# A change to a kernel

A Trainium2 kernel in raw Bass. Each change is traced through the code before it is run; then its result is given, and at the end why.

## The inputs

From the reference program:

~~~python
kernel_name = 'mk_macaron_d1_jaxref_r4_b3d023'
~~~

The reference program's inputs, by name, type and shape:

~~~text
L0_attn_x: float32 [2, 4096, 256]
L0_attn_Wk: float32 [256, 256]
L0_attn_bk: float32 [256]
L0_attn_Wv: float32 [256, 256]
L0_attn_bv: float32 [256]
L0_attn_ln_g: float32 [256]
L0_attn_ln_b: float32 [256]
L0_attn_Wo: float32 [256, 256]
L0_attn_bo: float32 [256]
L0_ffn_W_r: float32 [256, 256]
L0_ffn_W_k: float32 [256, 256]
L0_ffn_W_v: float32 [256, 256]
L0_ffn_mu_r: float32 [256]
L0_ffn_mu_k: float32 [256]
~~~

## The kernel

This version passes the check below. Parts that the changes do not touch are left out, as marked.

~~~python
from contextlib import ExitStack
import concourse.bass as bass
from concourse import mybir
F32 = mybir.dt.float32
F32R = mybir.dt.float32r
BF16 = mybir.dt.bfloat16
I32 = mybir.dt.int32
ALU = mybir.AluOpType
ACT = mybir.ActivationFunctionType
P = 128
LN_EPS = 1e-5
NORM_EPS = 1e-12
STAT = 6
def need(engine, semaphore, count):
    if isinstance(count, int) and count <= 0:
        return
    engine.wait_ge(semaphore, count)
def rounds(engine, n, peel, body):
    def has(first, left):
        return lambda b, d: (b + d >= 0 or not first) and b + d < 2 * (left + 1)
    body(0, has(True, peel))
    with engine.Fori(1, n - peel) as j:
        body(j, has(False, peel))
    for left in reversed(range(peel)):
        body(n - 1 - left, has(False, left))
def at(j, b, d):
    return j + (b + d) // 2, (b + d) % 2
def macaron(nc, x, w_kv, w_o, w_r, w_k, w_v, b_kv, b_o, columns, out):
    B, L, D = x.shape
    FC = D // P
    NT = L // P
    Q = D // 4
    CT = 4
    CW = CT * P
    NJ = NT // CT
    NP = NT // 2
    NS = B * NJ
    MS = B * NP
    assert B == 2 and D == 2 * P and L % CW == 0
    with ExitStack() as ctx:
        def sb(name, shape, dt=F32):
            return ctx.enter_context(nc.sbuf_tensor(name, shape, dt))
        def sem(name):
            return ctx.enter_context(nc.semaphore(name))
# ... lines 45 to 61 left out
        after = sb("after", [P, P])
# ... lines 63 to 102 left out
        bhalf = sb("bhalf", [P, 2, 2, 4, Q])
        rhalf = sb("rhalf", [P, 2, 2, 4, Q])
        bound = kact[:, :, :].rearrange("p b (t n) -> p b t n", n=D)
        ret = sb("ret", [P, 2, 2, D])
        normed = sb("normed", [P, 2, D])
        normedT = sb("normedT", [P, FC, 2 * P])
        bank = [ctx.enter_context(nc.psum_tensor(f"bank{i}", [P, 2, 512], F32)) for i in range(4)]
# ... lines 110 to 117 left out
        def tiles(tile, n):
            return res[:, bass.ds(tile * D, n * D)].rearrange("p (t n) -> p t n", n=D)
        def rows(dram, b, j, n):
            return dram[b, bass.ds(j * (n * P), n * P), :].rearrange("(t p) n -> p t n", p=P)
        consts_in = sem("consts_in")
        late_consts_in = sem("late_consts_in")
# ... lines 124 to 131 left out
        FFN_SEMS = ["st_done", "stats_done", "var_done", "rstd_done", "xn_done", "T_done", "carry_done", "xnT_done",
# ... lines 133 to 136 left out
        MEM_SEMS = ["st_done", "mv_done", "var_done", "std_done", "rstd_done", "scales_done", "xn_done", "T_done", "xnT_done",
                    "res_done", "K_done", "V_done", "ksq_done", "khalf_done", "ksum_done", "knorm_done", "kmax_done",
                    "kinv_done", "khat_done", "normed_done", "nT_done", "normedT_done", "O_done", "x_done"]
        m = {n: sem(f"m_{n}") for n in MEM_SEMS}
        def for_tiles(name):
            return [sem(f"m_{name}{i}_done") for i in range(2)]
        bprod_done, bhalf_done, bound_done = for_tiles("bprod"), for_tiles("bhalf"), for_tiles("bound")
        rprod_done, rhalf_done, ret_done = for_tiles("rprod"), for_tiles("rhalf"), for_tiles("ret")
        upto_done, after_done = for_tiles("upto"), for_tiles("after")
        def capped(count):
            return min(count, MS) if isinstance(count, int) else count
        def x_ready(engine, stage, b, j):
            if stage == 0:
                engine.wait_ge(x_in[b], 16 * (j + 1))
            else:
                engine.wait_ge(m["x_done"], MS)
        block = ctx.enter_context(nc.Block())
        def sum_up(engine, first, then, half_done, count, done):
            for o, a, b, op in first:
                last = engine.tensor_tensor(o, a, b, op)
            last.then_inc(half_done, 1)
            engine.wait_ge(half_done, count)
            for o, a, b, op in then:
                last = engine.tensor_tensor(o, a, b, op)
            last.then_inc(done, 1)
        def bind_sum(engine, j, b, i):
            s = 2 * j + b
            engine.wait_ge(bprod_done[i], s + 1)
            need(engine, after_done[i], s - 1)
            p, ha, hq = bprod[:, i, :, :], bhalf[:, i, 0, :, :], bhalf[:, i, 1, :, :]
            out4 = bound[:, b, i, :].rearrange("p (c n) -> p c n", n=Q)
            sum_up(engine,
                   [(ha[:, 0:3:2, :], p[:, 0:3:2, :], p[:, 5:8:2, :], ALU.subtract),
                    (ha[:, 1:4:2, :], p[:, 1:4:2, :], p[:, 4:7:2, :], ALU.add),
                    (hq[:, 0:3:2, :], p[:, 10:14:3, :], p[:, 15:7:-7, :], ALU.add),
                    (hq[:, 1:4:2, :], p[:, 11:13:1, :], p[:, 14:8:-5, :], ALU.subtract)],
                   [(out4[:, 0:1, :], ha[:, 0:1, :], hq[:, 0:1, :], ALU.subtract),
                    (out4[:, 1:4, :], ha[:, 1:4, :], hq[:, 1:4, :], ALU.add)],
                   bhalf_done[i], s + 1, bound_done[i])
        def ret_sum(engine, j, b, i):
            s = 2 * j + b
            engine.wait_ge(rprod_done[i], s + 1)
            need(engine, m["normed_done"], s - 1)
            p, ha, hq = rprod[:, i, :, :], rhalf[:, i, 0, :, :], rhalf[:, i, 1, :, :]
            out4 = ret[:, b, i, :].rearrange("p (c n) -> p c n", n=Q)
            sum_up(engine,
                   [(ha[:, 0:1, :], p[:, 0:1, :], p[:, 5:6, :], ALU.add),
                    (ha[:, 1:4, :], p[:, 4:13:4, :], p[:, 1:4, :], ALU.subtract),
                    (hq[:, 0:1, :], p[:, 10:11, :], p[:, 15:16, :], ALU.add),
                    (hq[:, 1:4:2, :], p[:, 14:8:-5, :], p[:, 11:5:-5, :], ALU.subtract),
                    (hq[:, 2:3, :], p[:, 7:8, :], p[:, 13:14, :], ALU.subtract)],
                   [(out4, ha, hq, ALU.add)],
                   rhalf_done[i], s + 1, ret_done[i])
        @block.sync
        def _(sp):
            def load_x(b, j):
                sp.dma_start(tiles(b * NT + j * CT, CT), rows(x, b, j, CT)).then_inc(x_in[b], 16)
            load_x(0, 0)
            for i, w in enumerate((w_k, w_r, w_v)):
                sp.dma_start(wffn[:, i, :, :], w.rearrange("(f p) n -> p f n", p=P)).then_inc(consts_in, 16)
            sp.dma_start(cols[:, :], columns).then_inc(consts_in, 16)
            load_x(1, 0)
            for dst, src in ((wkv[:, :, :], w_kv.rearrange("(f p) n -> p f n", p=P)),
                             (wo[:, :, :], w_o.rearrange("(f p) n -> p f n", p=P)),
                             (bias[:, 0:2 * D], b_kv.partition_broadcast(P)),
                             (bias[:, 2 * D:], b_o.partition_broadcast(P))):
                sp.dma_start(dst, src).then_inc(late_consts_in, 16)
            with sp.Fori(1, NJ) as j:
                for b in range(2):
                    sp.wait_ge(x_in[b], 16 * j)
                    load_x(b, j)
            done = ffn_sems[1]["res_done"]
            with sp.Fori(0, NJ) as j:
                for b in range(2):
                    sp.wait_ge(done, 2 * j + b + 1)
                    sp.dma_start(rows(out, b, j, CT), tiles(b * NT + j * CT, CT)).then_inc(x_out[b], 16)
            for b in range(2):
                sp.wait_ge(x_out[b], 16 * NJ)
        @block.vector
        def _(dve):
            own_steps = 0
            def own(instruction):
                nonlocal own_steps
                own_steps += 1
                instruction.then_inc(setup, 1)
                dve.wait_ge(setup, own_steps)
            def prepare_ffn():
                dve.wait_ge(consts_in, 16 * 4)
                own(nc.vector.tensor_scalar(wffn[:, 2, :, :], wffn[:, 2, :, :], 0.5, None, ALU.mult))
                own(nc.vector.tensor_copy(wffn_hi[:, :, :, :], wffn[:, :, :, :]))
                nc.vector.tensor_tensor(wffn_lo[:, :, :, :], wffn[:, :, :, :], wffn_hi[:, :, :, :].bitcast(F32),
                                        ALU.subtract).then_inc(weights_ready, 1)
            def prepare_memory():
# ... lines 230 to 233 left out
                dve.wait_ge(lnb_folded, 2)
                own(nc.vector.tensor_tensor(bias[:, 2 * D:], v_tok[:, 0, :], bias[:, 2 * D:], ALU.add))
                for f in range(FC):
                    nc.vector.tensor_scalar(wo[:, f, :], wo[:, f, :], lng[:, f:f + 1], None, ALU.mult)
# ... lines 238 to 246 left out
            def ffn(stage):
# ... lines 248 to 254 left out
                def aggregate(j, b):
                    for i in range(CT):
                        last = nc.vector.bn_aggr(mv[:, b, i, :], st[:, b, i, :])
                    last.then_inc(e["stats_done"], 1)
                def normalize(j, b):
                    s = 2 * j + b
                    dve.wait_ge(e["rstd_done"], s + 1)
                    need(dve, e["T_done"], s - 1)
                    t = tiles(b * NT + j * CT, CT)
                    for i in range(CT):
                        last = nc.vector.tensor_scalar(xn[:, b, i, :], t[:, i, :], mv[:, b, i, 0:1], rstd[:, b, i:i + 1],
                                                       ALU.subtract, ALU.mult)
                    last.then_inc(e["xn_done"], 1)
                def difference(j, b):
# ... lines 269 to 271 left out
                    nc.vector.tensor_tensor(diff[:, :, :], xnT[:, b, :, 1:CW + 1], xnT[:, b, :, 0:CW],
                                            ALU.subtract).then_inc(e["diff_done"], 1)
                def mix(j, b, dst, mu, read, done):
                    s = 2 * j + b
                    dve.wait_ge(e["diff_done"], s + 1)
                    for semaphore in read:
                        need(dve, e[semaphore], s)
                    for f in range(FC):
                        last = nc.vector.scalar_tensor_tensor(dst[:, f, :], diff[:, f, :], mu[:, f:f + 1],
                                                              xnT[:, b, f, 0:CW], ALU.mult, ALU.add)
                    last.then_inc(e[done], 1)
                def square_low(j, b, o):
                    s = 2 * j + b
                    dve.wait_ge(e["kacthi_done"], 2 * s + o + 1)
                    nc.vector.tensor_tensor(kact_lo[:, o, :], kact[:, o, :], kact_hi[:, o, :].bitcast(F32),
                                            ALU.subtract).then_inc(e["kactlo_done"], 1)
# ... lines 288 to 293 left out
                def mix_key(j, b):
                    mix(j, b, xk, muk, ["xkhi_done", "xklo_done"], "xk_done")
                def mix_receptance(j, b):
                    mix(j, b, xr, mur, ["xrhi_done", "xrlo_done"], "xr_done")
                def own_wait(s):
                    dve.wait_ge(e["st_done"], s + 1)
                    nc.vector.memset(spare[:, :], 0.0)
# ... lines 301 to 312 left out
                def body(j, has):
                    for b in range(2):
                        nj, nb = at(j, b, 1)
                        ahead, last = has(b, 1), not has(b, 2)
                        if has(b, -1):
                            gating(*at(j, b, -1))
                        if not last:
                            stats(j + 1, b)
                        if ahead:
                            difference(nj, nb)
                        square_low(j, b, 0)
                        if not last:
                            own_wait(2 * j + b + 2)
                            aggregate(j + 1, b)
                        if ahead:
                            mix_key(nj, nb)
                        square_low(j, b, 1)
                        if ahead:
                            mix_receptance(nj, nb)
                        if not last:
                            normalize(j + 1, b)
                rounds(dve, NJ, 1, body)
                gating(NJ - 1, 1)
            def mem():
                def ln_stats(r, ret_at, res_at):
                    q = (ret_at or res_at)[1]
                    need(dve, m["res_done"], capped(r - 1))
                    need(dve, m["normed_done"], r - 5)
                    if ret_at is not None:
                        pj, pb = ret_at
                        for i in range(2):
                            dve.wait_ge(ret_done[i], r - 3)
                            last = nc.vector.bn_stats(n_st[:, q, i, :], ret[:, pb, i, :])
                    if res_at is not None:
                        jj, bb = res_at
                        t = tiles(bb * NT + jj * 2, 2)
                        for i in range(2):
                            last = nc.vector.bn_stats(n_st[:, q, 2 + i, :], t[:, i, :])
                    last.then_inc(m["st_done"], 1)
                def ln_variance(r, ret_at, res_at):
                    q = (ret_at or res_at)[1]
                    lo, hi = (0 if ret_at is not None else 2), (4 if res_at is not None else 2)
                    for i in range(lo, hi):
                        last = nc.vector.bn_aggr(n_mv[:, q, i, :], n_st[:, q, i, :])
                    last.then_inc(m["mv_done"], 1)
                    dve.wait_ge(m["mv_done"], r + 1)
                    pj = ret_at[0] if ret_at is not None else 0
                    nc.vector.tensor_tensor(n_var[:, q, lo:hi], n_mv[:, q, lo:hi, 1],
                                            eps4[:, bass.ds(pj, 1), lo:hi].rearrange("p j i -> p (j i)"), ALU.add).then_inc(m["var_done"], 1)
                def ln_scales(r, ret_at, res_at):
                    q = (ret_at or res_at)[1]
                    lo, hi = (0 if ret_at is not None else 2), (4 if res_at is not None else 2)
                    dve.wait_ge(m["std_done"], r + 1)
                    nc.vector.reciprocal(n_rstd[:, q, lo:hi], n_std[:, q, lo:hi]).then_inc(m["rstd_done"], 1)
                    dve.wait_ge(m["rstd_done"], r + 1)
                    if res_at is not None:
                        nc.vector.tensor_scalar(n_gain[:, q, :], n_rstd[:, q, 2:4], 1.0, None, ALU.add)
                    nc.vector.scalar_tensor_tensor(n_shift[:, q, lo:hi], n_mv[:, q, lo:hi, 0], -1.0, n_rstd[:, q, lo:hi],
                                                   ALU.mult, ALU.mult).then_inc(m["scales_done"], 1)
                def key_max(j, b):
                    dve.wait_ge(m["knorm_done"], 2 * j + b + 1)
                    nc.vector.tensor_scalar(knorm[:, :, :], knorm[:, :, :], NORM_EPS, None, ALU.max).then_inc(m["kmax_done"], 1)
                def key_inverse(j, b):
                    s = 2 * j + b
                    dve.wait_ge(m["kmax_done"], s + 1)
                    need(dve, m["khat_done"], s)
                    nc.vector.reciprocal(kinv[:, :, :], knorm[:, :, :]).then_inc(m["kinv_done"], 1)
                def key_unit(j, b):
                    s = 2 * j + b
                    dve.wait_ge(m["kinv_done"], s + 1)
                    dve.wait_ge(m["ksq_done"], s + 1)
                    need(dve, rprod_done[1], s - 1)
                    nc.vector.tensor_tensor(khat[:, b, :, :].rearrange("p t (c n) -> p t c n", n=Q),
                                            keys[b].rearrange("p t (c n) -> p t c n", n=Q),
                                            kinv[:, :, :].unsqueeze(2).to_broadcast([P, 2, 4, Q]), ALU.mult).then_inc(m["khat_done"], 1)
                def all_products(dst, b, i, of, done):
                    nc.vector.tensor_tensor(
                        dst[:, i, :, :].rearrange("p (a b) n -> p a b n", a=4),
                        of.rearrange("p (a n) -> p a n", n=Q).unsqueeze(2).to_broadcast([P, 4, 4, Q]),
                        khat[:, b, i, :].rearrange("p (b n) -> p b n", n=Q).unsqueeze(1).to_broadcast([P, 4, 4, Q]),
                        ALU.mult).then_inc(done, 1)
                def bind(j, b, i):
                    s = 2 * j + b
                    dve.wait_ge(m["khat_done"], s + 1)
                    dve.wait_ge(m["V_done"], s + 1)
                    need(dve, bound_done[i], s)
                    all_products(bprod, b, i, values[b][:, i, :], bprod_done[i])
                def retrieve(j, b, i):
                    s = 2 * j + b
                    need(dve, ret_done[i], s)
                    dve.wait_ge(upto_done[i], s + 1)
                    all_products(rprod, b, i, memory[b], rprod_done[i])
                def residual(j, b):
                    s = 2 * j + b
                    dve.wait_ge(m["O_done"], s + 1)
                    dve.wait_ge(m["res_done"], s + 1)
                    t = tiles(b * NT + j * 2, 2)
                    nc.vector.tensor_tensor(t, o_bank, t, ALU.add).then_inc(m["x_done"], 1)
                dve.wait_ge(ffn_sems[0]["res_done"], NS)
                for r in range(3):
                    where = None, (r // 2, r % 2)
                    ln_stats(r, *where)
                    dve.wait_ge(m["st_done"], r + 1)
                    ln_variance(r, *where)
                    ln_scales(r, *where)
                key_max(0, 0)
                key_inverse(0, 0)
                key_unit(0, 0)
                bind(0, 0, 0)
                bind(0, 0, 1)
                def body(j, has):
                    for b in range(2):
                        s = 2 * j + b
                        ahead = has(b, 1)
                        if ahead:
                            key_max(*at(j, b, 1))
                        retrieve(j, b, 0)
                        if ahead:
                            key_inverse(*at(j, b, 1))
                            key_unit(*at(j, b, 1))
                            bind(*at(j, b, 1), 0)
                        where = at(j, b, -1) if has(b, -1) else None, at(j, b, 3) if has(b, 3) else None
                        ln_stats(s + 3, *where)
                        dve.wait_ge(m["st_done"], s + 4)
                        if ahead:
                            bind(*at(j, b, 1), 1)
                        ln_variance(s + 3, *where)
                        ret_sum(nc.vector, j, b, 0)
                        ln_scales(s + 3, *where)
                        retrieve(j, b, 1)
                        if has(b, -2):
                            residual(*at(j, b, -2))
                rounds(dve, NP, 2, body)
                where = (NP - 1, 1), None
                ln_stats(MS + 3, *where)
                dve.wait_ge(m["st_done"], MS + 4)
                residual(NP - 1, 0)
                ln_variance(MS + 3, *where)
                ln_scales(MS + 3, *where)
                residual(NP - 1, 1)
            ffn(0)
            mem()
            ffn(1)
        @block.scalar
        def _(act):
            def ffn(stage):
                e = ffn_sems[stage]
                def evict_xT(j, b, first):
                    s = 2 * j + b
                    act.wait_ge(e["T_done"], s + 1)
                    need(act, e["xr_done"], s - 1)
                    if not first:
                        nc.scalar.copy(xnT[:, b, :, 0:1], xnT[:, b, :, CW:CW + 1]).then_inc(e["carry_done"], 1)
                        act.wait_ge(e["carry_done"], s - 1)
                    nc.scalar.copy(xnT[:, b, :, 1:CW + 1], xT_ps).then_inc(e["xnT_done"], 1)
                def key_high(j, b):
                    s = 2 * j + b
                    act.wait_ge(e["xk_done"], s + 1)
                    need(act, e["k_done"], 2 * s)
                    nc.scalar.copy(xk_hi[:, :, :], xk[:, :, :]).then_inc(e["xkhi_done"], 1)
                def receptance_high(j, b):
                    s = 2 * j + b
                    act.wait_ge(e["xr_done"], s + 1)
                    need(act, e["r_done"], s)
                    nc.scalar.copy(xr_hi[:, :, :], xr[:, :, :]).then_inc(e["xrhi_done"], 1)
                def key_activation(j, b, o):
                    s = 2 * j + b
                    act.wait_ge(e["k_done"], 2 * s + o + 1)
                    need(act, e["kactlo_done"], 2 * s)
                    nc.scalar.activation(relu_k[:, o, :], k_ps[:, o, :], ACT.Relu).then_inc(e["relu_done"], 1)
                    act.wait_ge(e["relu_done"], 2 * s + o + 1)
                    nc.scalar.activation(kact[:, o, :], relu_k[:, o, :], ACT.Square).then_inc(e["kact_done"], 1)
                    act.wait_ge(e["kact_done"], 2 * s + o + 1)
                    need(act, e["v_done"], s)
                    nc.scalar.copy(kact_hi[:, o, :], kact[:, o, :]).then_inc(e["kacthi_done"], 1)
                def sigmoid(j, b):
                    s = 2 * j + b
                    act.wait_ge(e["r_done"], s + 1)
                    need(act, e["gated_done"], s)
                    nc.scalar.activation(gate, r_tok, ACT.Sigmoid).then_inc(e["gate_done"], 1)
                if stage == 0:
                    act.wait_ge(consts_pool, POOL_CONSTS)
                else:
                    act.wait_ge(shift_zeroed, 1)
                evict_xT(0, 0, True)
                key_high(0, 0)
                receptance_high(0, 0)
                def body(j, has):
                    for b in range(2):
                        nj, nb = at(j, b, 1)
                        ahead = has(b, 1)
                        if ahead:
                            evict_xT(nj, nb, not has(b, -1))
                        key_activation(j, b, 0)
                        key_activation(j, b, 1)
                        if ahead:
                            key_high(nj, nb)
                        sigmoid(j, b)
                        if ahead:
                            receptance_high(nj, nb)
                rounds(act, NJ, 1, body)
            def mem():
                def std(r, q, lo, hi):
                    act.wait_ge(m["var_done"], r + 1)
                    nc.scalar.activation(n_std[:, q, lo:hi], n_var[:, q, lo:hi], ACT.Sqrt).then_inc(m["std_done"], 1)
                def normalize(j, b):
                    s = 2 * j + b
                    act.wait_ge(m["scales_done"], s + 1)
                    need(act, m["T_done"], s)
                    t = tiles(b * NT + j * 2, 2)
                    for i in range(2):
                        last = nc.scalar.activation(m_xn[:, i, :], t[:, i, :], ACT.Identity, bias=n_shift[:, b, 2 + i:3 + i],
                                                    scale=n_rstd[:, b, 2 + i:3 + i])
                    last.then_inc(m["xn_done"], 1)
                def add_normalized(j, b):
                    t = tiles(b * NT + j * 2, 2)
                    for i in range(2):
                        last = nc.scalar.activation(t[:, i, :], t[:, i, :], ACT.Identity, bias=n_shift[:, b, 2 + i:3 + i],
                                                    scale=n_gain[:, b, i:i + 1])
                    last.then_inc(m["res_done"], 1)
                def evict_xT(j, b):
                    s = 2 * j + b
                    act.wait_ge(m["T_done"], s + 1)
                    need(act, m["V_done"], s)
                    nc.scalar.copy(m_xnT[:, :, :], t_bank).then_inc(m["xnT_done"], 1)
                def key_square(j, b):
                    s = 2 * j + b
                    act.wait_ge(m["K_done"], s + 1)
                    need(act, m["ksum_done"], s)
                    nc.scalar.activation(ksq[:, :, :], keys[b], ACT.Square).then_inc(m["ksq_done"], 1)
                def key_norm(j, b):
                    s = 2 * j + b
                    act.wait_ge(m["ksum_done"], s + 1)
                    need(act, m["kinv_done"], s)
                    nc.scalar.activation(knorm[:, :, :], ksum[:, :, 0:Q], ACT.Sqrt).then_inc(m["knorm_done"], 1)
                def ret_normalize(j, b):
                    s = 2 * j + b
                    act.wait_ge(m["scales_done"], s + 5)
                    need(act, m["nT_done"], s)
                    for i in range(2):
                        last = nc.scalar.activation(normed[:, i, :], ret[:, b, i, :], ACT.Identity, bias=n_shift[:, b, i:i + 1],
                                                    scale=n_rstd[:, b, i:i + 1])
                    last.then_inc(m["normed_done"], 1)
                def evict_nT(j, b):
                    s = 2 * j + b
                    act.wait_ge(m["nT_done"], s + 1)
                    need(act, m["O_done"], s)
                    nc.scalar.copy(normedT[:, :, :], t_bank).then_inc(m["normedT_done"], 1)
                std(0, 0, 2, 4)
                normalize(0, 0)
                evict_xT(0, 0)
                add_normalized(0, 0)
                std(1, 1, 2, 4)
                normalize(0, 1)
                key_square(0, 0)
                evict_xT(0, 1)
                key_norm(0, 0)
                add_normalized(0, 1)
                key_square(0, 1)
                std(2, 0, 2, 4)
                normalize(1, 0)
                def body(j, has):
                    for b in range(2):
                        behind = has(b, -2)
                        if has(b, 1):
                            key_norm(*at(j, b, 1))
                        if has(b, 2):
                            evict_xT(j + 1, b)
                        if behind:
                            ret_normalize(j - 1, b)
                        if has(b, 2):
                            add_normalized(j + 1, b)
                        if behind:
                            evict_nT(j - 1, b)
                        if has(b, 2):
                            key_square(j + 1, b)
                        std(2 * j + b + 3, 1 - b, 0 if has(b, -1) else 2, 4 if has(b, 3) else 2)
                        if has(b, 3):
                            normalize(*at(j, b, 3))
                rounds(act, NP, 2, body)
                ret_normalize(NP - 1, 0)
                evict_nT(NP - 1, 0)
                std(MS + 3, 1, 0, 2)
                ret_normalize(NP - 1, 1)
                evict_nT(NP - 1, 1)
            ffn(0)
            mem()
            ffn(1)
        @block.gpsimd
        def _(pool):
            def prepare():
                nc.gpsimd.memset(ident[:, :], 0.0)
                nc.gpsimd.memset(upto[:, :], 1.0)
                nc.gpsimd.memset(after[:, :], 1.0)
                nc.gpsimd.memset(zeros[:, :], 0.0)
                nc.gpsimd.memset(xnT[:, :, :, 0:1], 0.0)
                nc.gpsimd.memset(minus_half[:, :], -0.5)
                nc.gpsimd.memset(eps_tile[:, :], LN_EPS)
                nc.gpsimd.iota(pos[:, :], pattern=[[P, NT]], base=1, channel_multiplier=1).then_inc(consts_pool, 1)
                pool.wait_ge(consts_pool, 1)
                nc.gpsimd.affine_select(out=ident[:, :], in_=ident[:, :], compare_op=ALU.not_equal, fill=1.0,
                                        base=0, pattern=[[-1, P]], channel_multiplier=1)
                nc.gpsimd.affine_select(out=upto[:, :], in_=upto[:, :], compare_op=ALU.is_ge, fill=0.0,
                                        base=0, pattern=[[1, P]], channel_multiplier=-1)
                nc.gpsimd.affine_select(out=after[:, :], in_=after[:, :], compare_op=ALU.is_gt, fill=0.0,
                                        base=0, pattern=[[-1, P]], channel_multiplier=1).then_inc(consts_pool, 1)
            prepare()
            def ffn(stage):
                e = ffn_sems[stage]
                def inverse_std(j, b):
                    s = 2 * j + b
                    pool.wait_ge(e["stats_done"], s + 1)
                    nc.gpsimd.tensor_tensor(rstd[:, b, :], mv[:, b, :, 1], eps_tile[:, :], ALU.add).then_inc(e["var_done"], 1)
                    pool.wait_ge(e["var_done"], s + 1)
                    nc.gpsimd.tensor_tensor(rstd[:, b, :], rstd[:, b, :], minus_half[:, :], ALU.pow).then_inc(e["rstd_done"], 1)
                def key_low(j, b):
                    s = 2 * j + b
                    pool.wait_ge(e["xkhi_done"], s + 1)
                    nc.gpsimd.tensor_tensor(xk_lo[:, :, :], xk[:, :, :], xk_hi[:, :, :].bitcast(F32),
                                            ALU.subtract).then_inc(e["xklo_done"], 1)
                def receptance_low(j, b):
                    s = 2 * j + b
                    pool.wait_ge(e["xrhi_done"], s + 1)
                    nc.gpsimd.tensor_tensor(xr_lo[:, :, :], xr[:, :, :], xr_hi[:, :, :].bitcast(F32),
                                            ALU.subtract).then_inc(e["xrlo_done"], 1)
                def residual(j, b):
                    s = 2 * j + b
                    pool.wait_ge(e["gated_done"], s + 1)
                    t = tiles(b * NT + j * CT, CT)
                    nc.gpsimd.tensor_tensor(t, t, gated, ALU.add).then_inc(e["res_done"], 1)
                for b in range(2):
                    inverse_std(0, b)
                key_low(0, 0)
                receptance_low(0, 0)
                def body(j, has):
                    for b in range(2):
                        nj, nb = at(j, b, 1)
                        if has(b, -1):
                            residual(*at(j, b, -1))
                        if has(b, 2):
                            inverse_std(j + 1, b)
                        if has(b, 1):
                            key_low(nj, nb)
                            receptance_low(nj, nb)
                rounds(pool, NJ, 1, body)
                residual(NJ - 1, 1)
            def mem():
                def key_sum(j, b):
                    s = 2 * j + b
                    pool.wait_ge(m["ksq_done"], s + 1)
                    need(pool, m["knorm_done"], s)
                    nc.gpsimd.tensor_tensor(ksum[:, :, :], ksq[:, :, 0:2 * Q], ksq[:, :, 2 * Q:4 * Q], ALU.add).then_inc(m["khalf_done"], 1)
                    pool.wait_ge(m["khalf_done"], s + 1)
                    nc.gpsimd.tensor_tensor(ksum[:, :, 0:Q], ksum[:, :, 0:Q], ksum[:, :, Q:2 * Q], ALU.add).then_inc(m["ksum_done"], 1)
                pool.wait_ge(ffn_sems[0]["xr_done"], NS)
                nc.gpsimd.memset(xnT[:, :, :, 0:1], 0.0).then_inc(shift_zeroed, 1)
                key_sum(0, 0)
                bind_sum(nc.gpsimd, 0, 0, 0)
                bind_sum(nc.gpsimd, 0, 0, 1)
                key_sum(0, 1)
                def body(j, has):
                    for b in range(2):
                        if has(b, -1):
                            ret_sum(nc.gpsimd, *at(j, b, -1), 1)
                        if has(b, 1):
                            bind_sum(nc.gpsimd, *at(j, b, 1), 0)
                            bind_sum(nc.gpsimd, *at(j, b, 1), 1)
                        if has(b, 2):
                            key_sum(j + 1, b)
                rounds(pool, NP, 2, body)
                ret_sum(nc.gpsimd, NP - 1, 1, 1)
            ffn(0)
            mem()
            ffn(1)
        @block.tensor
        def _(pe):
            def fold_bias():
                pe.wait_ge(lnb_folded, 1)
                for f in range(FC):
                    last = nc.tensor.matmul(v_tok[:, 0, :], lnb_rows[:, f, :], wo[:, f, :], start=f == 0, stop=f == FC - 1)
                last.then_inc(lnb_folded, 1)
            def parts(out_ap, high, low, f_high, f_low):
                n = 3 * FC
                k = 0
                for f in range(FC):
                    for w, v in ((high, f_high), (low, f_high), (high, f_low)):
                        last = nc.tensor.matmul(out_ap, w(f), v(f), start=k == 0, stop=k == n - 1)
                        k += 1
                return last
            def ffn(stage):
                e = ffn_sems[stage]
                def transposes(j, b):
                    s = 2 * j + b
                    pe.wait_ge(e["xn_done"], s + 1)
                    need(pe, e["xnT_done"], s)
                    for f in range(FC):
                        for i in range(CT):
                            last = nc.tensor.transpose(xT_ps[:, f, i * P:(i + 1) * P], xn[:, b, i, f * P:(f + 1) * P], ident[:, :])
                    last.then_inc(e["T_done"], 1)
                def key(j, b):
                    s = 2 * j + b
                    pe.wait_ge(e["xklo_done"], s + 1)
                    need(pe, e["relu_done"], 2 * s)
                    for o in range(FC):
                        parts(k_ps[:, o, :],
                              lambda f: wffn_hi[:, 0, f, o * P:(o + 1) * P], lambda f: wffn_lo[:, 0, f, o * P:(o + 1) * P],
                              lambda f: xk_hi[:, f, :], lambda f: xk_lo[:, f, :]).then_inc(e["k_done"], 1)
                def by_token(dst, x_hi, x_lo, w):
                    for i in range(CT):
                        last = parts(dst[:, i, :],
                                     lambda f: x_hi[:, f, i * P:(i + 1) * P], lambda f: x_lo[:, f, i * P:(i + 1) * P],
                                     lambda f: wffn_hi[:, w, f, :], lambda f: wffn_lo[:, w, f, :])
                    return last
                def receptance(j, b):
                    s = 2 * j + b
                    pe.wait_ge(e["xrlo_done"], s + 1)
                    need(pe, e["gate_done"], s)
                    by_token(r_tok, xr_hi, xr_lo, 1).then_inc(e["r_done"], 1)
                def value(j, b):
                    s = 2 * j + b
                    pe.wait_ge(e["kactlo_done"], 2 * s + 2)
                    need(pe, e["gated_done"], s)
                    by_token(v_tok, kact_hi, kact_lo, 2).then_inc(e["v_done"], 1)
                if stage == 1:
                    pe.wait_ge(m["x_done"], MS)
                else:
                    pe.wait_ge(consts_pool, POOL_CONSTS)
                transposes(0, 0)
                pe.wait_ge(weights_ready, 1)
                def body(j, has):
                    for b in range(2):
                        first = not has(b, -1)
                        if has(b, 1):
                            transposes(*at(j, b, 1))
                        key(j, b)
                        if stage == 0 and first:
                            fold_bias()
                        receptance(j, b)
                        if stage == 0 and first:
                            pe.wait_ge(mem_ready, 1)
                        value(j, b)
                rounds(pe, NJ, 1, body)
            def mem():
                def transposes(j, b):
                    s = 2 * j + b
                    pe.wait_ge(m["xn_done"], s + 1)
                    need(pe, m["xnT_done"], s)
                    need(pe, m["normedT_done"], s - 4)
                    for f in range(FC):
                        for i in range(2):
                            last = nc.tensor.transpose(t_bank[:, f, i * P:(i + 1) * P], m_xn[:, i, f * P:(f + 1) * P], ident[:, :])
                    last.then_inc(m["T_done"], 1)
                def project(dst, col, done):
                    for i in range(2):
                        for f in range(FC):
                            nc.tensor.matmul(dst[:, i, :], m_xnT[:, f, i * P:(i + 1) * P], wkv[:, f, col:col + D],
                                             start=f == 0, stop=False)
                        last = nc.tensor.matmul(dst[:, i, :], ones[:, :], bias3[:, col:col + D], start=False, stop=True)
                    last.then_inc(done, 1)
                def project_keys(j, b):
                    s = 2 * j + b
                    pe.wait_ge(m["xnT_done"], s + 1)
                    need(pe, m["khat_done"], s - 1)
                    project(keys[b], 0, m["K_done"])
                def project_values(j, b):
                    s = 2 * j + b
                    need(pe, bprod_done[1], s - 1)
                    project(values[b], D, m["V_done"])
                def sum_upto(j, b, i):
                    s = 2 * j + b
                    pe.wait_ge(bound_done[i], s + 1)
                    nc.tensor.matmul(memory[b], upto[:, :], bound[:, b, i, :], start=False, stop=True,
                                     skip_group_check=True).then_inc(upto_done[i], 1)
                def sum_after(j, b, i):
                    s = 2 * j + b
                    pe.wait_ge(rprod_done[i], s + 1)
                    nc.tensor.matmul(memory[b], after[:, :], bound[:, b, i, :], start=False, stop=True,
                                     skip_group_check=True).then_inc(after_done[i], 1)
                def ret_transposes(j, b):
                    s = 2 * j + b
                    pe.wait_ge(m["normed_done"], s + 1)
                    pe.wait_ge(m["xnT_done"], capped(s + 5))
                    for f in range(FC):
                        for i in range(2):
                            last = nc.tensor.transpose(t_bank[:, f, i * P:(i + 1) * P], normed[:, i, f * P:(f + 1) * P], ident[:, :])
                    last.then_inc(m["nT_done"], 1)
                def output(j, b):
                    s = 2 * j + b
                    pe.wait_ge(m["normedT_done"], s + 1)
                    need(pe, m["x_done"], s)
                    for i in range(2):
                        for f in range(FC):
                            nc.tensor.matmul(o_bank[:, i, :], normedT[:, f, i * P:(i + 1) * P], wo[:, f, :],
                                             start=f == 0, stop=False)
                        last = nc.tensor.matmul(o_bank[:, i, :], ones[:, :], bias3[:, 2 * D:], start=False, stop=True)
                    last.then_inc(m["O_done"], 1)
                pe.wait_ge(ffn_sems[0]["gated_done"], NS)
                for b in range(2):
                    nc.tensor.matmul(memory[b], upto[:, :], zeros[:, :], start=True, stop=True, skip_group_check=True)
                for b in range(2):
                    transposes(0, b)
                    project_keys(0, b)
                    project_values(0, b)
                def body(j, has):
                    for b in range(2):
                        sum_upto(j, b, 0)
                        if has(b, 2):
                            transposes(j + 1, b)
                        sum_after(j, b, 0)
                        sum_upto(j, b, 1)
                        if has(b, -2):
                            ret_transposes(j - 1, b)
                        if has(b, 2):
                            project_keys(j + 1, b)
                        if has(b, -2):
                            output(j - 1, b)
                        if has(b, 2):
                            project_values(j + 1, b)
                        sum_after(j, b, 1)
                rounds(pe, NP, 2, body)
                for b in range(2):
                    ret_transposes(NP - 1, b)
                    output(NP - 1, b)
            ffn(0)
            mem()
            ffn(1)
POOL_CONSTS = 2
def kernel(L0_attn_x, L0_attn_Wk, L0_attn_bk, L0_attn_Wv, L0_attn_bv, L0_attn_ln_g, L0_attn_ln_b, L0_attn_Wo, L0_attn_bo,
           L0_ffn_W_r, L0_ffn_W_k, L0_ffn_W_v, L0_ffn_mu_r, L0_ffn_mu_k):
    import numpy as np
    import concourse.bacc as bacc
    from concourse.bass_utils import run_bass_kernel_spmd
    def by_component(a):
        a = np.asarray(a)
        return a.reshape(a.shape[0] // 4, 4, -1).transpose(1, 0, 2).reshape(a.shape)
    arrays = {
        "x": np.asarray(L0_attn_x),
# ... lines 850 to 861 left out
    args = [nc.dram_tensor(name, a.shape, mybir.dt.from_np(a.dtype), kind="ExternalInput").ap() for name, a in arrays.items()]
    out = nc.dram_tensor("out", arrays["x"].shape, F32, kind="ExternalOutput").ap()
    macaron(nc, *args, out)
    r = run_bass_kernel_spmd(nc, [arrays], core_ids=[0])
    return r.results[0]["out"]
~~~

## The check

Each version is built for the chip and then run in the instruction-level simulator with its race detector on. The run must end, and the outputs must be finite and agree with the reference within bounds. A version can fail by a data race, a semaphore race, a deadlock, NaN or inf, wrong values, a read of memory that it has not written, or a refusal by the build. The simulator fills memory that was never written with NaN and refuses most reads of bytes that still belong to an earlier tile. The race detector takes semaphore waits and drains, with what follows from them, as order. Queue order serves between TensorE's matmuls and transposes, except in the row-tile case below; on another engine it does not order a compute instruction's write after an earlier compute instruction's read, whatever the distance. It also counts as data races, when nothing orders them, two engines on one PSUM bank and 32-partition quadrant, reads included; two matmuls from different row tiles of one tiling mode into one bank and quadrant; and two Pool instructions in which different Q7 cores both read or both write the same 16 partitions, the cores being counted from each operand's start partition. A wait on an engine's compute instruction covers its earlier compute instructions. Most reads of SBUF or PSUM bytes last written under another tensor's name are refused, padding included.

## Change 1, to the kernel above

~~~diff
--- before.py
+++ after.py
@@ -151,42 +151,55 @@
             else:
                 engine.wait_ge(m["x_done"], MS)
         block = ctx.enter_context(nc.Block())
-        def sum_up(engine, first, then, half_done, count, done):
-            for o, a, b, op in first:
-                last = engine.tensor_tensor(o, a, b, op)
-            last.then_inc(half_done, 1)
-            engine.wait_ge(half_done, count)
-            for o, a, b, op in then:
+        def additions(engine, operations, done):
+            for o, a, b, op in operations:
                 last = engine.tensor_tensor(o, a, b, op)
             last.then_inc(done, 1)
         def bind_sum(engine, j, b, i):
+            bind_halves(engine, j, b, i)
+            bind_total(engine, j, b, i)
+        def bind_halves(engine, j, b, i):
             s = 2 * j + b
             engine.wait_ge(bprod_done[i], s + 1)
-            need(engine, after_done[i], s - 1)
+            need(engine, bound_done[i], s)
             p, ha, hq = bprod[:, i, :, :], bhalf[:, i, 0, :, :], bhalf[:, i, 1, :, :]
-            out4 = bound[:, b, i, :].rearrange("p (c n) -> p c n", n=Q)
-            sum_up(engine,
+            additions(engine,
                    [(ha[:, 0:3:2, :], p[:, 0:3:2, :], p[:, 5:8:2, :], ALU.subtract),
                     (ha[:, 1:4:2, :], p[:, 1:4:2, :], p[:, 4:7:2, :], ALU.add),
                     (hq[:, 0:3:2, :], p[:, 10:14:3, :], p[:, 15:7:-7, :], ALU.add),
                     (hq[:, 1:4:2, :], p[:, 11:13:1, :], p[:, 14:8:-5, :], ALU.subtract)],
+                   bhalf_done[i])
+        def bind_total(engine, j, b, i):
+            s = 2 * j + b
+            engine.wait_ge(bhalf_done[i], s + 1)
+            need(engine, after_done[i], s - 1)
+            ha, hq = bhalf[:, i, 0, :, :], bhalf[:, i, 1, :, :]
+            out4 = bound[:, b, i, :].rearrange("p (c n) -> p c n", n=Q)
+            additions(engine,
                    [(out4[:, 0:1, :], ha[:, 0:1, :], hq[:, 0:1, :], ALU.subtract),
                     (out4[:, 1:4, :], ha[:, 1:4, :], hq[:, 1:4, :], ALU.add)],
-                   bhalf_done[i], s + 1, bound_done[i])
+                   bound_done[i])
         def ret_sum(engine, j, b, i):
+            ret_halves(engine, j, b, i)
+            ret_total(engine, j, b, i)
+        def ret_halves(engine, j, b, i):
             s = 2 * j + b
             engine.wait_ge(rprod_done[i], s + 1)
-            need(engine, m["normed_done"], s - 1)
+            need(engine, ret_done[i], s)
             p, ha, hq = rprod[:, i, :, :], rhalf[:, i, 0, :, :], rhalf[:, i, 1, :, :]
-            out4 = ret[:, b, i, :].rearrange("p (c n) -> p c n", n=Q)
-            sum_up(engine,
+            additions(engine,
                    [(ha[:, 0:1, :], p[:, 0:1, :], p[:, 5:6, :], ALU.add),
                     (ha[:, 1:4, :], p[:, 4:13:4, :], p[:, 1:4, :], ALU.subtract),
                     (hq[:, 0:1, :], p[:, 10:11, :], p[:, 15:16, :], ALU.add),
                     (hq[:, 1:4:2, :], p[:, 14:8:-5, :], p[:, 11:5:-5, :], ALU.subtract),
                     (hq[:, 2:3, :], p[:, 7:8, :], p[:, 13:14, :], ALU.subtract)],
-                   [(out4, ha, hq, ALU.add)],
-                   rhalf_done[i], s + 1, ret_done[i])
+                   rhalf_done[i])
+        def ret_total(engine, j, b, i):
+            s = 2 * j + b
+            engine.wait_ge(rhalf_done[i], s + 1)
+            need(engine, m["normed_done"], s - 1)
+            additions(engine, [(ret[:, b, i, :], rhalf[:, i, 0, :, :].rearrange("p c n -> p (c n)"),
+                                rhalf[:, i, 1, :, :].rearrange("p c n -> p (c n)"), ALU.add)], ret_done[i])
         @block.sync
         def _(sp):
             def load_x(b, j):
@@ -349,26 +362,33 @@
                         for i in range(2):
                             last = nc.vector.bn_stats(n_st[:, q, 2 + i, :], t[:, i, :])
                     last.then_inc(m["st_done"], 1)
-                def ln_variance(r, ret_at, res_at):
-                    q = (ret_at or res_at)[1]
-                    lo, hi = (0 if ret_at is not None else 2), (4 if res_at is not None else 2)
+                def ln_span(ret_at, res_at):
+                    return (ret_at or res_at)[1], (0 if ret_at is not None else 2), (4 if res_at is not None else 2)
+                def ln_moments(r, ret_at, res_at):
+                    q, lo, hi = ln_span(ret_at, res_at)
                     for i in range(lo, hi):
                         last = nc.vector.bn_aggr(n_mv[:, q, i, :], n_st[:, q, i, :])
                     last.then_inc(m["mv_done"], 1)
+                def ln_variance(r, ret_at, res_at):
+                    q, lo, hi = ln_span(ret_at, res_at)
                     dve.wait_ge(m["mv_done"], r + 1)
                     pj = ret_at[0] if ret_at is not None else 0
                     nc.vector.tensor_tensor(n_var[:, q, lo:hi], n_mv[:, q, lo:hi, 1],
                                             eps4[:, bass.ds(pj, 1), lo:hi].rearrange("p j i -> p (j i)"), ALU.add).then_inc(m["var_done"], 1)
-                def ln_scales(r, ret_at, res_at):
-                    q = (ret_at or res_at)[1]
-                    lo, hi = (0 if ret_at is not None else 2), (4 if res_at is not None else 2)
+                def ln_inverse(r, ret_at, res_at):
+                    q, lo, hi = ln_span(ret_at, res_at)
                     dve.wait_ge(m["std_done"], r + 1)
                     nc.vector.reciprocal(n_rstd[:, q, lo:hi], n_std[:, q, lo:hi]).then_inc(m["rstd_done"], 1)
+                def ln_scales(r, ret_at, res_at):
+                    q, lo, hi = ln_span(ret_at, res_at)
                     dve.wait_ge(m["rstd_done"], r + 1)
                     if res_at is not None:
                         nc.vector.tensor_scalar(n_gain[:, q, :], n_rstd[:, q, 2:4], 1.0, None, ALU.add)
                     nc.vector.scalar_tensor_tensor(n_shift[:, q, lo:hi], n_mv[:, q, lo:hi, 0], -1.0, n_rstd[:, q, lo:hi],
                                                    ALU.mult, ALU.mult).then_inc(m["scales_done"], 1)
+                def ln_all(r, ret_at, res_at):
+                    for step in (ln_moments, ln_variance, ln_inverse, ln_scales):
+                        step(r, ret_at, res_at)
                 def key_max(j, b):
                     dve.wait_ge(m["knorm_done"], 2 * j + b + 1)
                     nc.vector.tensor_scalar(knorm[:, :, :], knorm[:, :, :], NORM_EPS, None, ALU.max).then_inc(m["kmax_done"], 1)
@@ -413,42 +433,45 @@
                     where = None, (r // 2, r % 2)
                     ln_stats(r, *where)
                     dve.wait_ge(m["st_done"], r + 1)
-                    ln_variance(r, *where)
-                    ln_scales(r, *where)
+                    ln_all(r, *where)
                 key_max(0, 0)
                 key_inverse(0, 0)
                 key_unit(0, 0)
                 bind(0, 0, 0)
                 bind(0, 0, 1)
+                key_max(0, 1)
+                key_inverse(0, 1)
                 def body(j, has):
                     for b in range(2):
                         s = 2 * j + b
-                        ahead = has(b, 1)
-                        if ahead:
-                            key_max(*at(j, b, 1))
-                        retrieve(j, b, 0)
-                        if ahead:
-                            key_inverse(*at(j, b, 1))
+                        if has(b, 1):
                             key_unit(*at(j, b, 1))
                             bind(*at(j, b, 1), 0)
+                        retrieve(j, b, 0)
                         where = at(j, b, -1) if has(b, -1) else None, at(j, b, 3) if has(b, 3) else None
                         ln_stats(s + 3, *where)
                         dve.wait_ge(m["st_done"], s + 4)
-                        if ahead:
+                        if has(b, 1):
                             bind(*at(j, b, 1), 1)
+                        ln_moments(s + 3, *where)
+                        ret_halves(nc.vector, j, b, 0)
                         ln_variance(s + 3, *where)
-                        ret_sum(nc.vector, j, b, 0)
+                        ret_total(nc.vector, j, b, 0)
+                        ln_inverse(s + 3, *where)
+                        retrieve(j, b, 1)
                         ln_scales(s + 3, *where)
-                        retrieve(j, b, 1)
+                        if has(b, 2):
+                            key_max(j + 1, b)
                         if has(b, -2):
-                            residual(*at(j, b, -2))
+                            residual(j - 1, b)
+                        if has(b, 2):
+                            key_inverse(j + 1, b)
                 rounds(dve, NP, 2, body)
                 where = (NP - 1, 1), None
                 ln_stats(MS + 3, *where)
                 dve.wait_ge(m["st_done"], MS + 4)
                 residual(NP - 1, 0)
-                ln_variance(MS + 3, *where)
-                ln_scales(MS + 3, *where)
+                ln_all(MS + 3, *where)
                 residual(NP - 1, 1)
             ffn(0)
             mem()
@@ -569,24 +592,23 @@
                 key_norm(0, 0)
                 add_normalized(0, 1)
                 key_square(0, 1)
+                key_norm(0, 1)
                 std(2, 0, 2, 4)
                 normalize(1, 0)
                 def body(j, has):
                     for b in range(2):
-                        behind = has(b, -2)
-                        if has(b, 1):
-                            key_norm(*at(j, b, 1))
-                        if has(b, 2):
-                            evict_xT(j + 1, b)
+                        ahead, behind = has(b, 2), has(b, -2)
                         if behind:
                             ret_normalize(j - 1, b)
-                        if has(b, 2):
+                        if ahead:
+                            evict_xT(j + 1, b)
                             add_normalized(j + 1, b)
+                            key_square(j + 1, b)
                         if behind:
                             evict_nT(j - 1, b)
-                        if has(b, 2):
-                            key_square(j + 1, b)
                         std(2 * j + b + 3, 1 - b, 0 if has(b, -1) else 2, 4 if has(b, 3) else 2)
+                        if ahead:
+                            key_norm(j + 1, b)
                         if has(b, 3):
                             normalize(*at(j, b, 3))
                 rounds(act, NP, 2, body)
@@ -668,17 +690,18 @@
                 nc.gpsimd.memset(xnT[:, :, :, 0:1], 0.0).then_inc(shift_zeroed, 1)
                 key_sum(0, 0)
                 bind_sum(nc.gpsimd, 0, 0, 0)
+                key_sum(0, 1)
                 bind_sum(nc.gpsimd, 0, 0, 1)
-                key_sum(0, 1)
                 def body(j, has):
                     for b in range(2):
                         if has(b, -1):
                             ret_sum(nc.gpsimd, *at(j, b, -1), 1)
                         if has(b, 1):
                             bind_sum(nc.gpsimd, *at(j, b, 1), 0)
-                            bind_sum(nc.gpsimd, *at(j, b, 1), 1)
                         if has(b, 2):
                             key_sum(j + 1, b)
+                        if has(b, 1):
+                            bind_sum(nc.gpsimd, *at(j, b, 1), 1)
                 rounds(pool, NP, 2, body)
                 ret_sum(nc.gpsimd, NP - 1, 1, 1)
             ffn(0)
@@ -816,19 +839,18 @@
                 def body(j, has):
                     for b in range(2):
                         sum_upto(j, b, 0)
+                        if has(b, -1):
+                            sum_after(*at(j, b, -1), 1)
                         if has(b, 2):
                             transposes(j + 1, b)
+                            project_keys(j + 1, b)
                         sum_after(j, b, 0)
                         sum_upto(j, b, 1)
                         if has(b, -2):
                             ret_transposes(j - 1, b)
-                        if has(b, 2):
-                            project_keys(j + 1, b)
-                        if has(b, -2):
                             output(j - 1, b)
                         if has(b, 2):
                             project_values(j + 1, b)
-                        sum_after(j, b, 1)
                 rounds(pe, NP, 2, body)
                 for b in range(2):
                     ret_transposes(NP - 1, b)
~~~

### Trace

1. The diff in order.
- `sum_up` becomes `additions`. `bind_sum` and `ret_sum` each split into halves and total, with waits on `bhalf_done`, `rhalf_done`, `bound_done`, `ret_done`, `after_done`, `normed_done`.
- `ln_variance` and `ln_scales` split into `ln_moments`, `ln_variance`, `ln_inverse`, `ln_scales`; `ln_all` runs the four.
- VectorE: the prologue gains `key_max(0, 1)` and `key_inverse(0, 1)`. The body is reordered, and key work moves to step s+2.
- ScalarE: the prologue gains `key_norm(0, 1)` ahead of `std(2, 0, 2, 4)`. The body is reordered.
- Pool: `key_sum` moves between the two `bind_sum` calls, in prologue and body.
- TensorE: `sum_after(..., 1)` moves into the next step, and `project_keys` moves up beside `transposes`.

2. Split sums: do the half buffers stay protected? `bind_halves` at step s overwrites `bhalf[:, i]`, last read by `bind_total` at s-1. `need(engine, bound_done[i], s)` covers that read. `bind_total` overwrites `bound[:, b, i]`, last read by TensorE at s-2 through `sum_after`, and `need(engine, after_done[i], s - 1)` is the count after s-2. For `ret_halves`, `need(engine, ret_done[i], s)` covers the earlier total. `ret_total` keeps `normed_done` at s-1, which covers `ret_normalize(s-2)`. The total flattens `rhalf` to `[P, D]`, matching `ret[:, b, i, :]`. Both splits are ordered.

3. Layer-norm split: does any consumer start before its producer? `ln_variance` waits `mv_done` r+1, `ln_inverse` waits `std_done` r+1, and `ln_scales` waits `rstd_done` r+1. All increments remain one per call, so the data order is sound. The wait that matters for progress is `dve.wait_ge(m["std_done"], r + 1)`, which needs ScalarE to reach its matching `std`.

4. VectorE prologue by hand. It runs r = 0, 1, 2 before any key work. At r=0, `ln_inverse` waits `std_done` 1; at r=1, 2; at r=2, 3. Only after the r=2 call of `ln_all` returns do these lines come: `key_max(0, 0)`, `key_inverse(0, 0)`, `key_unit(0, 0)`, `bind(0, 0, 0)`. So on this queue the first increments of `kinv_done` and `bprod_done[0]` lie behind `std_done` reaching 3.

5. ScalarE prologue by hand. `std(0, 0, 2, 4)` brings `std_done` to 1, and `std(1, 1, 2, 4)` brings it to 2. Then come `normalize(0, 1)`, `key_square(0, 0)`, `evict_xT(0, 1)`, `key_norm(0, 0)`, `add_normalized(0, 1)`, `key_square(0, 1)`, the new `key_norm(0, 1)`, and only then `std(2, 0, 2, 4)`, which would give the third increment.
- `key_norm(0, 0)` has s = 0: it waits `ksum_done` 1, and `need(act, m["kinv_done"], 0)` returns at once. Pool's first `key_sum(0, 0)` needs only `ksq_done` 1, so this passes.
- `key_square(0, 1)` waits `K_done` 2 and `ksum_done` 1, both reachable.
- `key_norm(0, 1)` has s = 1: `act.wait_ge(m["ksum_done"], s + 1)` asks for 2, and `need(act, m["kinv_done"], s)` asks for 1.

6. Can `kinv_done` reach 1 before ScalarE passes that point? The only increment is in `key_inverse`, whose first call on VectorE follows the r loop. The r=2 call there waits `std_done` 3, and the third `std` sits behind `key_norm(0, 1)` on ScalarE. Each queue waits for an instruction behind the other's wait: a closed cycle with no alternative incrementer.

7. Does `ksum_done` 2 close a second way? Pool's order is `key_sum(0, 0)`, `bind_sum(nc.gpsimd, 0, 0, 0)`, `key_sum(0, 1)`. `bind_halves(0, 0, 0)` waits `bprod_done[0]` 1, incremented by VectorE's `bind(0, 0, 0)`, again after the r loop. So `ksum_done` stays at 1, and the first of `key_norm(0, 1)`'s two waits is already unmeetable.

8. Could the counts be looser than they appear? `std_done` is incremented once per `std` call, on the single `activation`. The `m` semaphores are separate from the `ffn_sems` groups, and the printed memory stage is the place that increments them. Before the change, ScalarE issued `std(2, 0, 2, 4)` directly after `key_square(0, 1)`, and `key_norm` for step 1 stood in the body, so `std_done` 3 came without any key inverse. The new line changes exactly that. The Trainium skill states ScalarE and VectorE queues are strict FIFO, so `std(2, ...)` cannot overtake a waiting `key_norm`.

9. Remaining places, body at middle step s.
- `key_unit(s+1)` waits `rprod_done[1]` s, covering the reads of `khat[b]` at s-1.
- `key_inverse(s+2)` waits `khat_done` s+2, covering `key_unit(s+1)`'s read of `kinv`.
- `key_norm(s+2)` waits `kinv_done` s+2, covering the read of `knorm`.
- On ScalarE, `add_normalized(s+2)` still follows `evict_xT(s+2)`, whose `T_done` wait implies `xn_done`. The in-place write of `t` after `normalize`'s read therefore stays ordered.
- The steady body's waits on ScalarE, Pool and TensorE point to the same step's earlier work or to step s-1, and no cycle was found there.

10. TensorE: the moved `sum_after(*at(j, b, -1), 1)` accumulates into `memory[1-b]` before that half's next `sum_upto`, so the sums per b keep their order. The last one, for the final step, is dropped; nothing printed reads `memory` afterwards, and `bind_total` asks `after_done` only up to s-1. `sum_upto(j, b, 0)` may now run while VectorE reads `memory[1-b]`; which banks the two memories occupy is in left-out lines, so that stays undecided.

11. Weighing. The cycle of steps 5 to 7 is met in the memory stage's prologue, before the reordered loop begins, and depends on no timing. The undecided bank question lies beyond it and would never be reached. The forecast is that ScalarE stops in `key_norm(0, 1)`, VectorE in `ln_inverse` at r=2 and Pool in `bind_halves(0, 0, 0)`, and the run hangs.

Verdict before the run: it deadlocks (chance of passing: 2 in 100).

### Result

The version deadlocked.

~~~text
DeadlockException: Deadlock detected!
simulate(): machine quiescent with 20 timeline(s) still parked — deadlock:
  core 0 I-1619: parked on SemWait { wait: SyncWait { sync_type: semaphore, id: 176, ant_name: Some("m_ksum_done"), wait_mode: sem_ge_imm, wait_value: Some(2), wait_reg: None }, receive_overhead_ns: 4 }
  core 0 I-2195: parked on SemWait { wait: SyncWait { sync_type: semaphore, id: 186, ant_name: Some("m_bprod0_done"), wait_mode: sem_ge_imm, wait_value: Some(1), wait_reg: None }, receive_overhead_ns: 35 }
  core 0 I-3127: parked on SemWait { wait: SyncWait { sync_type: semaphore, id: 190, ant_name: Some("m_bound0_done"), wait_mode: sem_ge_imm, wait_value: Some(1), wait_reg: None }, receive_overhead_ns: 29 }
  core 0 I-3970: parked on SemWait { wait: SyncWait { sync_type: semaphore, id: 161, ant_name: Some("f1_res_done"), wait_mode: sem_ge_reg, wait_value: None, wait_reg: Some("SP_tmp_108") }, receive_overhead_ns: 0 }
[cut]
~~~

## Trying a fix

Steps 4 to 7 already found it. I-1619, `m_ksum_done` at 2, is ScalarE's `key_norm(0, 1)`; I-2195, `m_bprod0_done` at 1, is Pool's `bind_halves(0, 0, 0)`. I-3127 and I-3970 wait downstream; the rest is cut. The repair must issue `std(2, 0, 2, 4)` before that `key_norm`.

~~~diff
--- before.py
+++ after.py
@@ -593,6 +593,6 @@
                 add_normalized(0, 1)
                 key_square(0, 1)
+                std(2, 0, 2, 4)
                 key_norm(0, 1)
-                std(2, 0, 2, 4)
                 normalize(1, 0)
                 def body(j, has):
~~~

With `std_done` at 3, VectorE leaves the r loop and supplies `kinv_done` 1 and `bprod_done[0]` 1; Pool then reaches `key_sum(0, 1)`, so both waits of `key_norm(0, 1)` are met. The order now matches the body's, and no count changes. The main risk is hidden behind the hang: the moved `sum_after` beside a VectorE read of the other memory, whose banks are in left-out lines. Eight banks likely leave one for each memory, so a pass is favoured. Chance of passing: 86 in 100.

The patched version passed the check.

The run confirms that the swapped prologue lines cure the hang in the simulator; the patched version was not run on a chip. Both calls stay in the prologue, and only `key_norm(0, 1)` gives up its earlier place. The first try's "must issue" is too strong: deferring VectorE's r = 2 `ln_all` past `bind(0, 0, 0)` would open the cycle too. Its likely bank for each memory is a guess at left-out lines, still undecided.

## Why change 1 failed

An unmet wait holds back every later instruction of its own engine's stream, and no other printed line supplies the missing increments. Before the change, the third `std` stood ahead of every ScalarE wait that needed a key inverse. The chip would hang too; the Trainium skill's page on hangs names unsatisfiable semaphore waits as a cause.

The trace in hindsight. The forecast of a deadlock was right. Steps 5 to 7 decided it. VectorE's place at r = 2 is not in the printed part of the message, but follows from the code. Step 10's open doubt, whether the two `memory` halves share a PSUM bank, rested on left-out lines; the patched version keeps the same TensorE order and the checker reported no conflict, but the chip is not settled by that. The steady-body reading of step 9 is likewise borne out by the passing run in the simulator only.

To carry over. When a wait is moved ahead of an increment that another engine needs, follow every semaphore it waits on back through each queue, and check that none of the increments it needs stands behind the instruction now delayed.
